# A change to a kernel

A Trainium2 kernel in raw Bass. Each change is traced through the code before it is run; then its result is given, and at the end why.

## The inputs

From the reference program:

~~~python
kernel_name = 'mk_gnn_preln_d2_gnn_r32_4d8591'
~~~

The reference program's inputs, by name, type and shape:

~~~text
x: float32 [50000, 128]
src: int32 [50000]
dst: int32 [50000]
edge_type_130: int32 [50000]
edge_weight: float32 [50000]
L0_gnn_W_in: float32 [128, 128]
L0_gnn_b_in: float32 [128]
L0_gnn_W1: float32 [128, 128]
L0_gnn_att1_src: float32 [4, 32]
L0_gnn_att1_dst: float32 [4, 32]
L0_gnn_bias1: float32 [128]
L0_gnn_W2: float32 [128, 128]
L0_gnn_att2_src: float32 [4, 32]
L0_gnn_att2_dst: float32 [4, 32]
L0_gnn_bias2: float32 [128]
L0_gnn_g1: float32 [128]
L0_gnn_be1: float32 [128]
L0_gnn_g2: float32 [128]
L0_gnn_be2: float32 [128]
L0_gnn_Wo1: float32 [128, 128]
L0_gnn_bo1: float32 [128]
L0_gnn_Wo2: float32 [128, 128]
L0_gnn_bo2: float32 [128]
L0_gnn_w_hop: float32 [128]
L0_gnn_W_out: float32 [128, 128]
L0_gnn_b_out: float32 [128]
L1_gnn_rel_emb: float32 [130, 128]
L1_gnn_neigh_w: float32 [128, 128]
L1_gnn_gamma: float32 [128]
L1_gnn_beta: float32 [128]
~~~

## The kernel

This version passes the check below. Parts that the changes do not touch are left out, as marked.

~~~python
from contextlib import ExitStack
import numpy as np
import concourse.bass as bass
from concourse import mybir
F32 = mybir.dt.float32
I32 = mybir.dt.int32
ALU = mybir.AluOpType
ACT = mybir.ActivationFunctionType
AX = mybir.AxisListType
N = 50000
C = 128
H = 4
D = C // H
A = 4
POOL_SETUP = 14
SL = 3
G = 512
IT = 33
NP = IT * SL * G
OSL = 4
OIT = 25
EC = IT * SL * A
EP = 128 * EC
NULL = EP
GW = C + 2 * H
PW = C + 2 * H
HW = C + 1
CW = 3 * HW + 1
LW = C + 2
# ... lines 30 to 34 left out
class Steps:
    def __init__(self, eng, sem, i=None, per_iteration=0, base=0):
        self.eng, self.sem, self.i, self.per, self.base, self.n = eng, sem, i, per_iteration, base, 0
    def value(self):
        own = self.base + self.n
        return own if self.i is None or isinstance(self.i, int) and self.i == 0 else self.i * self.per + own
# ... lines 41 to 43 left out
    def wait(self):
        self.eng.wait_ge(self.sem, self.value())
# ... lines 46 to 48 left out
class Phase:
    def __init__(self, nc, tag):
        self.nc, self.tag, self.stack, self.used = nc, tag, ExitStack(), []
# ... lines 52 to 55 left out
    def sem(self, name):
        self.used.append(self.nc.alloc_semaphore(f"{self.tag}_{name}"))
        return self.used[-1]
    def clear(self):
        self.nc.clear_and_free_semaphores(self.used)
        self.nc.all_engine_barrier()
    def sems(self, name, n=SL):
        return [self.sem(f"{name}{s}") for s in range(n)]
    def sb(self, name, shape, dt=F32):
        return self.stack.enter_context(self.nc.sbuf_tensor(f"{self.tag}_{name}", shape, dt))
    def sbs(self, name, shape, dt=F32, n=SL):
        return [self.sb(f"{name}{s}", shape, dt) for s in range(n)]
# ... lines 68 to 75 left out
    def __init__(self, eng, sem):
        self.eng, self.sem = eng, sem
    def tick(self):
        self.eng.sem_inc(self.sem, 1)
def rounds(eng, body, turns=IT):
    body(0)
    with eng.Fori(1, turns) as i:
        body(i)
def double_rounds(eng, body):
    body(0, 0)
    body(1, 1)
    with eng.Fori(0, (IT - 3) // 2) as j:
        body(j * 2 + 2, 0)
        body(j * 2 + 3, 1)
# ... lines 90 to 95 stand in the diff
    return v.rearrange("(a n) -> a n", a=1)
VECTORS = ("b_in", "g1", "be1", "g2", "be2", "bo1", "bo2", "gamma", "beta", "w_hop")
WEIGHTS = ("W_in", "Wo1", "Wo2", "W_out", "W1", "W2")
def setup(nc, t, d, r):
    with Phase(nc, "su") as ph:
# ... lines 101 to 122 left out
        dsti = ph.sb("dsti", [128, EC], I32)
        dstf = ph.sb("dstf", [128, EC + 1])
        nd = ph.sb("nd", [128, 1], I32)
# ... lines 126 to 129 left out
        sidx = ph.sb("sidx", [128, EC], I32)
        eidx = ph.sb("eidx", [128, EC], I32)
        nulli = ph.sb("nulli", [128, EC], I32)
# ... lines 133 to 151 left out
        pc = ph.ps("pc")
# ... lines 153 to 164 left out
        def _(sp):
# ... lines 166 to 171 left out
            sp.dma_start(t["last_edge"][0:NP, :].rearrange("(p e) a -> p (e a)", p=128), nulli[:, :]).then_inc(stored, 16)
            for name, lo, w in (("pg", 0, PW), ("pc", PW, CW), ("p1", PW, HW + 1), ("p2", PW, HW + 1), ("pl", PW + CW, LW)):
# ... lines 174 to 180 left out
        def _(pool):
# ... lines 182 to 202 left out
            st.done(nc.gpsimd.iota(r["spare"][:, :], pattern=[[1, 1]], base=EP + 1, channel_multiplier=1))
# ... lines 204 to 213 left out
        def _(pe):
# ... lines 215 to 226 left out
            for k in range(2):
                last = nc.tensor.matmul(pc[:, k * 128:(k + 1) * 128], dfb[:, k, :], ident[:, :], start=True, stop=True)
# ... lines 229 to 243 left out
        def _(dve):
# ... lines 245 to 255 left out
            st.link(v_.tensor_scalar(sidf[:, :], sidf[:, :], float(NP), None, ALU.add))
# ... lines 257 to 278 left out
            st.link(v_.scalar_tensor_tensor(r["carry"][:, :], pc[:, 0:128], dstf[:, EC - 1:EC], ut[:, :],
                                            ALU.is_equal, ALU.mult))
            st.link(v_.scalar_tensor_tensor(r["carry_mask"][:, :], pc[:, 128:256], dstf[:, 0:1], lt[:, :],
# ... lines 282 to 308 left out
def value(eng, v):
    return v if isinstance(v, int) else eng.snap(v)
def node_rows(ap, i, s, slots=SL):
    v = ap.rearrange("(g p a) c -> g p (a c)", p=128, a=A)
    g = i * slots + s
    return v[g] if isinstance(g, int) else v[bass.ds(g, 1)].rearrange("o p f -> (o p) f")
# ... lines 315 to 317 left out
def edge_rows(ap, i, s, lo=0, hi=None):
    v = ap[0:EP, :].rearrange("(p j) c -> p j c", p=128)
# ... lines 320 to 339 left out
def row_norms(nc, st, pace, norms, shift_ready):
# ... lines 341 to 348 left out
    st.link(v_.tensor_scalar(half.bitcast(I32), var.bitcast(I32), 1, None, ALU.logical_shift_right))
    st.link(v_.tensor_scalar(y.bitcast(I32), half.bitcast(I32), -1.0, float(0x5F3759DF), ALU.mult, ALU.add))
    for _ in range(3):
# ... lines 352 to 361 left out
def evacuate(nc, st, g, pg, pt, bias, ed, g_ready):
    st.done(nc.vector.tensor_tensor(g[:, 0:3, :], pg[:, 0:3 * GW].rearrange("p (a c) -> p a c", a=3),
# ... lines 364 to 366 left out
def project(nc, pg, pt, ht, w, g_done):
    for a in range(A):
        o = pg[:, a * GW:(a + 1) * GW] if a < 3 else pt[:, 0:GW]
        last = nc.tensor.matmul(o, ht[:, a * 128:(a + 1) * 128], w[:, :], start=True, stop=True)
    last.then_inc(g_done, 1)
def node_in(nc, t, d, r):
    with Phase(nc, "ni") as ph:
        x_in = ph.sems("x_in")
        idx_in = ph.sems("idx_in")
# ... lines 376 to 382 left out
        gelu_done = ph.sems("gelu_done")
# ... lines 384 to 395 left out
        sidx = ph.sbs("sidx", [128, A], I32)
        eidx = ph.sbs("eidx", [128, A], I32)
        pt = ph.pss("pt")
        pg = ph.pss("pg")
# ... lines 400 to 402 left out
        def _(sp):
            def load_x(i, s):
                sp.dma_start(x[s][:, :, :].rearrange("p a c -> p (a c)"), node_rows(d["x"], i, s)).then_inc(x_in[s], 16)
            def load_idx(i, s):
                sp.dma_start(sidx[s][:, :], edge_columns(t["sidx"], i, s)).then_inc(idx_in[s], 16)
                sp.dma_start(eidx[s][:, :], edge_columns(t["eidx"], i, s)).then_inc(idx_in[s], 16)
            def store(i, s):
                sp.dma_start(node_rows(t["g"], i, s), g[s][:, :, :].rearrange("p a c -> p (a c)")).then_inc(stored[s], 16)
                sp.dma_start(node_rows(t["ed"], i, s), ed[s][:, :, :].rearrange("p a c -> p (a c)")).then_inc(stored[s], 16)
            def body(i):
                seen, used = value(sp, i + 1), value(sp, i * 64 + 64)
                if not isinstance(i, int):
                    before, was = sp.snap(i), sp.snap(i - 1)
                    for s in range(SL):
                        sp.wait_ge(g_ready[s], before)
                        store(was, s)
                for s in range(SL):
                    sp.wait_ge(xn_ready[s], seen)
                    load_x(i + 1, s)
                for s in range(SL):
                    sp.wait_ge(scattered[s], used)
                    load_idx(i + 1, s)
            for s in range(SL):
                load_x(0, s)
                load_idx(0, s)
            body(0)
            with sp.Fori(1, IT - 1) as i:
                body(i)
            for i in (IT - 2, IT - 1):
                for s in range(SL):
                    sp.wait_ge(g_ready[s], i + 1)
                    store(i, s)
# ... lines 435 to 437 left out
        def _(pool):
            pace = Pace(pool, pool_pace)
            def body(i):
                for s in range(SL):
                    pool.wait_ge(idx_in[s], i * 32 + 32)
                    pace.tick()
                    for a in range(A):
                        nc.gpsimd.indirect_dma_start(out=t["last_edge"], out_offset=at(sidx[s][:, a:a + 1]),
                                                     in_=eidx[s][:, a:a + 1], in_offset=None).then_inc(scattered[s], 16)
# ... lines 447 to 450 left out
        def _(dve):
            pace = Pace(dve, dve_pace)
            def body(i):
                st = Steps(dve, step, i, K, 0 if isinstance(i, int) else FIRST - K)
                for s in range(SL):
                    dve.wait_ge(x_in[s], i * 16 + 16)
                    row_stats(nc, st, norms, x[s], s)
                if not isinstance(i, int):
                    for s in range(SL):
                        dve.wait_ge(xn_ready[s], i)
                row_norms(nc, st, pace, norms, shift_ready)
                if not isinstance(i, int):
                    for s in range(SL):
                        dve.wait_ge(g_done[s], i)
                        evacuate(nc, st, g[s], pg[s], pt[s], r["bias1_all"], ed[s], g_ready[s])
            rounds(dve, body)
            st = Steps(dve, step, IT, K, FIRST - K)
            for s in range(SL):
                dve.wait_ge(g_done[s], IT)
                evacuate(nc, st, g[s], pg[s], pt[s], r["bias1_all"], ed[s], g_ready[s])
        @block.tensor
        def _(pe):
            def body(i):
# ... lines 474 to 483 left out
                for s in range(SL):
                    pe.wait_ge(gelu_done[s], i + 1)
                    if not isinstance(i, int):
                        pe.wait_ge(stored[s], i * 32)
                    project(nc, pg[s], pt[s], ht[s], r["W1e"], g_done[s])
            rounds(pe, body)
        @block.scalar
        def _(act):
            def body(i):
                act.wait_ge(shift_ready, i + 1)
                for s in range(SL):
                    if not isinstance(i, int):
                        act.wait_ge(turned[s], i)
                    normalize(nc, norms, xn[s], x[s], s, ACT.Relu, xn_ready[s])
                for s in range(SL):
                    act.wait_ge(turned[s], i + 1)
                    nc.scalar.activation(xt[s][:, :], pt[s][:, :], ACT.Copy).then_inc(xt_ready[s], 1)
                for s in range(SL):
                    act.wait_ge(h_done[s], i + 1)
                    nc.scalar.activation(ht[s][:, :], pt[s][:, :], ACT.Gelu_apprx_tanh,
                                         bias=r["b_in"][:, 0:1]).then_inc(gelu_done[s], 1)
            rounds(act, body)
def fix_index(nc, t, d, r):
    with Phase(nc, "fi") as ph:
        got = ph.sem("got")
        step = ph.sem("dve_step")
        lasti = ph.sb("lasti", [128, 1], I32)
# ... lines 511 to 513 left out
        def _(pool):
            nc.gpsimd.indirect_dma_start(out=lasti[:, :], out_offset=None, in_=t["last_edge"][0:NP, :],
# ... lines 516 to 538 left out
def gat_edges(nc, t, d, r, tag, g_name, ed_name):
    with Phase(nc, tag) as ph:
        idx_in = ph.sems("idx_in")
# ... lines 542 to 548 left out
        srci = ph.sbs("srci", [128, A], I32)
        dsti = ph.sbs("dsti", [128, A], I32)
# ... lines 551 to 562 left out
        def _(sp):
            def load(i, s, js=None):
                sp.dma_start(srci[s][:, :], edge_columns(d["src"], i, s)).then_inc(idx_in[s], 16)
                sp.dma_start(dsti[s][:, :], edge_columns(d["dst"], i, s)).then_inc(idx_in[s], 16)
            def store(i, s):
                sp.dma_start(edge_rows(t["pg"], i, s), out[s][:, :, :]).then_inc(stored[s], 16)
            for s in range(SL):
                load(0, s)
            with sp.Fori(0, IT - 1) as i:
                ready = sp.snap(i + 1)
                for s in range(SL):
                    sp.wait_ge(row_ready[s], ready)
                    load(i + 1, s)
                    store(i, s)
            for s in range(SL):
                sp.wait_ge(row_ready[s], IT)
                store(IT - 1, s)
# ... lines 580 to 582 left out
        def _(pool):
            pace = Pace(pool, ph.sem("pool_pace"))
            def body(i):
                for s in range(SL):
                    if not isinstance(i, int):
                        pool.wait_ge(row_ready[s], i)
                    pool.wait_ge(idx_in[s], i * 32 + 32)
                    pace.tick()
                    for a in range(A):
                        nc.gpsimd.indirect_dma_start(out=rows[s][:, a, :], out_offset=None, in_=t[g_name],
                                                     in_offset=at(srci[s][:, a:a + 1])).then_inc(rows_in[s], 16)
                    for a in range(A):
                        nc.gpsimd.indirect_dma_start(out=edst[s][:, a, :], out_offset=None, in_=t[ed_name],
                                                     in_offset=at(dsti[s][:, a:a + 1])).then_inc(rows_in[s], 16)
# ... lines 597 to 599 left out
            def body(i):
                for s in range(SL):
                    act.wait_ge(arg_ready[s], i + 1)
                    nc.scalar.activation(wts[s][:, :, :, :], arg[s][:, :, :, :], ACT.Exp).then_inc(exp_done[s], 1)
            rounds(act, body)
        @block.vector
        def _(dve):
            v_ = nc.vector
            before = out[SL - 1]
            v_.memset(before[:, A - 1, 0:C + H], 0.0).then_inc(start, 1)
            v_.memset(before[:, A - 1, C + H:PW], -BIG).then_inc(start, 1)
            dve.wait_ge(start, 2)
            def body(i):
                st = Steps(dve, step, i, K)
                for s in range(SL):
# ... lines 615 to 640 left out
                    for a in range(A):
                        was = prev[:, 0:C] if a == 0 else o[:, a - 1, 0:C]
                        st.link(v_.tensor_tensor(tmp[:, :].rearrange("p (h d) -> p h d", h=H),
                                                 was.rearrange("p (h d) -> p h d", h=H),
# ... lines 645 to 655 left out
def softmax_fix(nc, t, d, r, tag, name, heads, width):
    per = C // heads
    sums, tops = C, C + heads
    with Phase(nc, tag) as ph:
# ... lines 660 to 681 left out
        pc = ph.ps("pc")
# ... lines 683 to 685 left out
        def _(pool):
            nc.gpsimd.indirect_dma_start(out=old[:, :], out_offset=None, in_=t[name][0:EP + 1, :],
# ... lines 688 to 693 left out
        def _(pe):
# ... lines 695 to 700 left out
            for h in range(heads):
                nc.tensor.matmul(pc[:, h * per:(h + 1) * per], w[:, h, :], tail[:, h * per:(h + 1) * per], start=True, stop=True)
                last = nc.tensor.matmul(pc[:, C + h:C + h + 1], w[:, h, :], tail[:, sums + h:sums + h + 1], start=True, stop=True)
# ... lines 704 to 711 left out
        def _(dve):
# ... lines 713 to 739 left out
            for lo, n in ((0, C), (sums, heads)):
# ... lines 741 to 745 left out
                st.link(v_.tensor_tensor(cut(t2[:, 0:n]), cut(pc[:, lo:lo + n]), f1, ALU.mult))
# ... lines 747 to 751 left out
def gat_args(nc, st, near, own, sc, arg, arg_ready):
    v_ = nc.vector
    top = near[:, :, C + H:PW]
# ... lines 755 to 759 left out
def gat_weights(nc, st, near, sc, f):
    v_ = nc.vector
    st.link(v_.tensor_tensor(sc[:, 2, :, :], near[:, :, C:C + H], f[:, 0, :, :], ALU.mult))
# ... lines 763 to 767 left out
def gat_mix(nc, st, near, own, sc, s, mixed):
# ... lines 769 to 772 left out
    st.done(v_.tensor_tensor(heads(near), heads(near), over(sc[:, 4, rows, :], D), ALU.mult))
    st.link(v_.tensor_tensor(heads(own), heads(own), over(sc[:, 5, rows, :], D), ALU.mult))
    v_.tensor_tensor(own[:, rows, 0:C], own[:, rows, 0:C], near[:, rows, 0:C], ALU.add).then_inc(mixed, 1)
def gather_rows(nc, out, src, idx, arrived):
    for a in range(A):
        nc.gpsimd.indirect_dma_start(out=out[:, a, :], out_offset=None, in_=src, in_offset=at(idx[:, a:a + 1])).then_inc(arrived, 16)
def gat_nodes(nc, t, d, r, layer):
    own_rows, gain, shift = (("g", "g1", "be1"), ("g2", "g2", "be2"))[layer - 1]
    project_next = layer == 1
    with Phase(nc, f"gn{layer}") as ph:
        own_in = ph.sems("own_in")
        idx_in = ph.sems("idx_in")
        near_in = ph.sems("near_in")
        step = ph.sem("dve_step")
        arg_ready = ph.sem("arg_ready")
        exp_done = ph.sem("exp_done")
        shift_ready = ph.sem("shift_ready")
        mixed = ph.sems("mixed")
        gelu_done = ph.sems("gelu_done")
        xn_ready = ph.sems("xn_ready")
        turned = ph.sems("turned")
        ht_ready = ph.sems("ht_ready")
        g_done = ph.sems("g_done")
        g_ready = ph.sems("g_ready")
        stored = ph.sems("stored")
        dve_pace = ph.sem("dve_pace")
# ... lines 799 to 805 stand in the diff
        y = ph.sbs("y", [128, A, C])
        norms = norm_tiles(ph)
        ht = ph.sbs("ht", [128, G])
        g = ph.sbs("g", [128, A, GW])
        ed = ph.sbs("ed", [128, A, H])
        pt = ph.pss("pt")
        pg = ph.pss("pg")
        block = ph.block()
        FIRST = NORM_STEPS + 10 + SL * 2
        K = FIRST + 2 * SL * project_next
# ... lines 816 to 823 stand in the diff
                if project_next:
                    sp.dma_start(node_rows(t["g2"], i, s), g[s][:, :, :].rearrange("p a c -> p (a c)")).then_inc(stored[s], 16)
                    sp.dma_start(node_rows(t["ed2"], i, s), ed[s][:, :, :].rearrange("p a c -> p (a c)")).then_inc(stored[s], 16)
# ... lines 827 to 855 stand in the diff
        def _(pool):
            pace = Pace(pool, pool_pace)
            def body(i, b):
                for s in range(SL):
                    pool.wait_ge(idx_in[s], i * 16 + 16)
# ... lines 861 to 867 stand in the diff
            pace = Pace(dve, dve_pace)
            def body(i, b):
                st = Steps(dve, step, i, K, FIRST - K if later(i) else 0)
                for s in range(SL):
                    dve.wait_ge(own_in[s], i * 16 + 16)
                for s in range(SL):
                    dve.wait_ge(near_in[s], i * 64 + 64)
                gat_args(nc, st, near[b], own, sc, arg, arg_ready)
                dve.wait_ge(exp_done, i + 1)
                gat_weights(nc, st, near[b], sc, f)
                for s in range(SL):
                    gat_mix(nc, st, near[b], own, sc, s, mixed[s])
                if project_next and later(i):
                    for s in range(SL):
                        dve.wait_ge(g_done[s], i)
                        evacuate(nc, st, g[s], pg[s], pt[s], r["bias2_all"], ed[s], g_ready[s])
                for s in range(SL):
                    dve.wait_ge(gelu_done[s], i + 1)
                    row_stats(nc, st, norms, y[s], s)
                row_norms(nc, st, pace, norms, shift_ready)
                assert st.n == (K if later(i) else FIRST), st.n
            double_rounds(dve, body)
            if project_next:
                st = Steps(dve, step, IT, K, FIRST - K)
                for s in range(SL):
                    dve.wait_ge(g_done[s], IT)
                    evacuate(nc, st, g[s], pg[s], pt[s], r["bias2_all"], ed[s], g_ready[s])
        @block.tensor
        def _(pe):
            def body(i):
# ... lines 898 to 906 left out
                for s in range(SL):
# ... lines 908 to 910 left out
                    project(nc, pg[s], pt[s], ht[s], r["W2e"], g_done[s])
            rounds(pe, body)
        @block.scalar
        def _(act):
            def body(i):
                act.wait_ge(arg_ready, i + 1)
                nc.scalar.activation(f[:, :, :, :], arg[:, :, :, :], ACT.Exp).then_inc(exp_done, 1)
                for s in range(SL):
# ... lines 919 to 921 left out
                    nc.scalar.activation(y[s][:, :, :], own[:, s * A:s * A + A, 0:C], ACT.Gelu_apprx_tanh).then_inc(gelu_done[s], 1)
# ... lines 923 to 932 left out
def ode_nodes(nc, t, d, r):
    with Phase(nc, "od") as ph:
# ... lines 935 to 953 left out
        srci = ph.sbs("srci", [128, A], I32, OSL)
        look = ph.sbs("look", [128, A], I32, OSL)
# ... lines 956 to 979 left out
            def body(i):
                for beat in range(MM):
                    for s in range(OSL):
                        stage(i, beat, s)
# ... lines 984 to 988 left out
        def _(sp):
# ... lines 990 to 995 left out
            def store(i, s):
                sp.dma_start(node_rows(t["h"], i, s, OSL), h[s][:, :, :].rearrange("p a c -> p (a c)")).then_inc(stored[s], 16)
            def body(i):
                turn, product, looked = value(sp, i + 1), value(sp, i * MM + 1), value(sp, i * 64 + 64)
# ... lines 1000 to 1003 left out
                if not isinstance(i, int):
                    before, was = sp.snap(i), sp.snap(i - 1)
                    for s in range(OSL):
                        sp.wait_ge(h_ready[s], before)
                        store(was, s)
# ... lines 1009 to 1016 left out
            with sp.Fori(1, OIT - 1) as i:
                body(i)
            for s in range(OSL):
                sp.wait_ge(h_ready[s], OIT - 1)
                store(OIT - 2, s)
# ... lines 1022 to 1024 left out
            for s in range(OSL):
                sp.wait_ge(h_ready[s], OIT)
                store(OIT - 1, s)
# ... lines 1028 to 1031 left out
        def _(pool):
            pace = Pace(pool, pool_pace)
            def look_up(i, e):
# ... lines 1035 to 1040 left out
                nc.gpsimd.indirect_dma_start(out=look[s][:, a:a + 1], out_offset=None, in_=t["last_edge"][0:NP, :],
# ... lines 1042 to 1059 left out
        def _(dve):
# ... lines 1061 to 1069 left out
            def middle(turn, s, n):
# ... lines 1071 to 1073 left out
                before = tk[0][s] if n == 0 else ut[s]
                v_.scalar_tensor_tensor(v[s][:, :], tt[s][:, :], 2.0, before[:, :], ALU.mult, ALU.add).then_inc(v_ready[s], 1)
# ... lines 1076 to 1166 left out
def hop_edges(nc, t, d, r, k):
    source, index, width = ((t["h"], d["src"], HW), (t["p1"][0:EP + 1, :], t["src_edge"], HW + 1),
                            (t["p2"][0:EP + 1, :], t["src_edge"], HW + 1))[k - 1]
    stores = 1 if k == 3 else 2
    with Phase(nc, f"h{k}") as ph:
        idx_in = ph.sems("idx_in")
# ... lines 1173 to 1178 left out
        idx = ph.sbs("idx", [128, A], I32)
# ... lines 1180 to 1186 left out
        def _(sp):
            def load(i, s):
                sp.dma_start(idx[s][:, :], edge_columns(index, i, s)).then_inc(idx_in[s], 16)
            def store(i, s):
                lo = (k - 1) * HW
                if k < 3:
                    sp.dma_start(edge_rows(t[f"p{k}"], i, s), out[s][:, :, :]).then_inc(stored[s], 16)
                    sp.dma_start(edge_rows(t["pc"], i, s, lo, lo + HW), out[s][:, :, 0:HW]).then_inc(stored[s], 16)
                else:
                    sp.dma_start(edge_rows(t["pc"], i, s, lo, CW), out[s][:, :, :]).then_inc(stored[s], 16)
            for s in range(SL):
                load(0, s)
            with sp.Fori(0, IT - 1) as i:
                ready = sp.snap(i + 1)
                for s in range(SL):
                    sp.wait_ge(row_ready[s], ready)
                    load(i + 1, s)
                    store(i, s)
            for s in range(SL):
                sp.wait_ge(row_ready[s], IT)
                store(IT - 1, s)
# ... lines 1208 to 1210 left out
        def _(pool):
            pace = Pace(pool, pool_pace)
            def body(i):
                for s in range(SL):
                    if not isinstance(i, int):
                        pool.wait_ge(row_ready[s], i)
                    pool.wait_ge(idx_in[s], i * 16 + 16)
                    pace.tick()
                    gather_rows(nc, rows[s], source, idx[s], rows_in[s])
            rounds(pool, body)
        @block.vector
        def _(dve):
# ... lines 1223 to 1225 left out
            def body(i):
                st = Steps(dve, step, i, K)
                for s in range(SL):
# ... lines 1229 to 1241 left out
                    for a in range(A):
                        was = prev[:, 0:HW] if a == 0 else o[:, a - 1, 0:HW]
                        ins = v_.scalar_tensor_tensor(o[:, a, 0:HW], was, same[:, a:a + 1], v[:, a, 0:HW], ALU.mult, ALU.add)
# ... lines 1245 to 1252 left out
def hop_fix(nc, t, d, r, k):
    name, width = (("p1", HW + 1), ("p2", HW + 1), ("pc", CW))[k - 1]
    with Phase(nc, f"hf{k}") as ph:
# ... lines 1256 to 1261 left out
        pc = ph.ps("pc")
        block = ph.block()
        @block.tensor
        def _(pe):
            nc.tensor.matmul(pc[:, 0:HW + 1], r["carry"][:, :], r["tail"][:, 0:HW + 1], start=True, stop=True).then_inc(summed, 1)
        @block.gpsimd
        def _(pool):
            nc.gpsimd.indirect_dma_start(out=old[:, :], out_offset=None, in_=t[name][0:EP + 1, :],
# ... lines 1270 to 1275 left out
        def _(dve):
# ... lines 1277 to 1281 left out
            st.link(v_.tensor_copy(carried[:, lo:lo + HW + 1], pc[:, 0:HW + 1]))
            dve.wait_ge(got, 16)
            part = carried[:, lo:lo + HW + 1] if k < 3 else carried[:, :]
            v_.tensor_tensor(old[:, :], old[:, :], part, ALU.add).then_inc(fixed, 1)
def hop_nodes(nc, t, d, r):
    with Phase(nc, "hn") as ph:
        own_in = ph.sems("own_in")
        x_in = ph.sems("x_in")
        idx_in = ph.sems("idx_in")
        near_in = ph.sems("near_in")
        step = ph.sem("dve_step")
        arg_ready = ph.sems("arg_ready")
        exp_done = ph.sems("exp_done")
        weighted = ph.sems("weighted")
        agg_done = ph.sems("agg_done")
        agg_ready = ph.sems("agg_ready")
        o_done = ph.sems("o_done")
        x1_ready = ph.sems("x1_ready")
        shift_ready = ph.sem("shift_ready")
        h2_ready = ph.sems("h2_ready")
        x1_stored = ph.sems("x1_stored")
        h2_stored = ph.sems("h2_stored")
        dve_pace = ph.sem("dve_pace")
        pool_pace = ph.sem("pool_pace")
# ... lines 1306 to 1312 stand in the diff
        arg = ph.sbs("arg", [128, A, 4])
        w = ph.sbs("w", [128, A, 4])
        agt = ph.sbs("agt", [128, G])
        x1 = ph.sbs("x1", [128, A, C])
# ... lines 1317 to 1319 left out
        pt = ph.pss("pt")
        po = ph.pss("po")
        block = ph.block()
        FIRST = 24 * SL
# ... lines 1324 to 1331 stand in the diff
                sp.dma_start(x[s][:, :, :].rearrange("p a c -> p (a c)"), node_rows(d["x"], i, s)).then_inc(x_in[s], 16)
            def store_x1(i, s):
# ... lines 1334 to 1364 stand in the diff
            for s in range(SL):
                sp.wait_ge(h2_ready[s], IT)
                store_h2(IT - 1, s)
            for s in range(SL):
                sp.wait_ge(x1_stored[s], IT * 16)
                sp.wait_ge(h2_stored[s], IT * 16)
        @block.gpsimd
        def _(pool):
            pace = Pace(pool, pool_pace)
            def body(i, b):
                for s in range(SL):
                    pool.wait_ge(idx_in[s], i * 16 + 16)
# ... lines 1377 to 1383 stand in the diff
            pace = Pace(dve, dve_pace)
            v_ = nc.vector
            def residual(st, i, s):
                dve.wait_ge(o_done[s], i)
                dve.wait_ge(x_in[s], i * 16)
                v_.tensor_tensor(x1[s][:, :, :], po[s][:, :].rearrange("p (a c) -> p a c", a=A), x[s][:, :, :],
                                 ALU.add).then_inc(x1_ready[s], 1)
                dve.wait_ge(x1_ready[s], i)
                row_stats(nc, st, norms, x1[s], s)
            def body(i, b):
                st = Steps(dve, step, i, K, FIRST - K if later(i) else 0)
                for s in range(SL):
                    dve.wait_ge(own_in[s], i * 16 + 16)
                    dve.wait_ge(near_in[s], i * 64 + 64)
                    st.done(v_.tensor_copy(sc[s][:, :, 0], own[s][:, :, C]))
                    st.link(v_.tensor_scalar(rc[s][:, :], near[b][s][:, :, 3 * HW], 1.0, None, ALU.max))
                    st.link(v_.reciprocal(rc[s][:, :], rc[s][:, :]))
                    dots = near[b][s][:, :, 0:3 * HW].rearrange("p a (k c) -> p a k c", k=3)[:, :, :, C]
                    rc3 = rc[s][:, :].unsqueeze(2).broadcast_to([128, A, 3])
                    st.link(v_.tensor_tensor(sc[s][:, :, 1:4], dots, rc3, ALU.mult))
                    st.link(v_.tensor_reduce(top[s][:, :], sc[s][:, :, :], AX.X, ALU.max))
                    v_.tensor_tensor(arg[s][:, :, :], sc[s][:, :, :], top[s][:, :].unsqueeze(2).broadcast_to([128, A, 4]),
                                     ALU.subtract).then_inc(arg_ready[s], 1)
                    if later(i):
# ... lines 1408 to 1419 left out
                    for a in range(A):
                        for k in range(4):
                            v = own[s][:, a, 0:C] if k == 0 else near[b][s][:, a, (k - 1) * HW:(k - 1) * HW + C]
# ... lines 1423 to 1427 left out
                assert st.n == (K if later(i) else FIRST), st.n
            double_rounds(dve, body)
# ... lines 1430 to 1462 left out
            def body(i):
                for s in range(SL):
                    act.wait_ge(arg_ready[s], i + 1)
                    nc.scalar.activation(w[s][:, :, :], arg[s][:, :, :], ACT.Exp).then_inc(exp_done[s], 1)
                    if s == SL - 1 and not isinstance(i, int):
                        hidden(i)
                    act.wait_ge(agg_done[s], i + 1)
                    if s == SL - 1 and not isinstance(i, int):
                        for q in range(SL):
                            act.wait_ge(h2_stored[q], i * 16)
                    nc.scalar.activation(agt[s][:, :], pt[s][:, :], ACT.Copy).then_inc(agg_ready[s], 1)
            rounds(act, body)
            hidden(IT)
def relation_edges(nc, t, d, r):
    with Phase(nc, "re") as ph:
        idx_in = ph.sems("idx_in")
# ... lines 1479 to 1489 left out
        srci = ph.sbs("srci", [128, A], I32)
        dsti = ph.sbs("dsti", [128, A], I32)
        rel = ph.sbs("rel", [128, G], I32)
# ... lines 1493 to 1506 left out
        def _(sp):
            def load(i, s):
                sp.dma_start(srci[s][:, :], edge_columns(d["src"], i, s)).then_inc(idx_in[s], 16)
                sp.dma_start(dsti[s][:, :], edge_columns(d["dst"], i, s)).then_inc(idx_in[s], 16)
# ... lines 1511 to 1515 left out
            def store(i, s):
                sp.dma_start(edge_rows(t["pl"], i, s), out[s][:, :, :]).then_inc(stored[s], 16)
            for s in range(SL):
                load(0, s)
            with sp.Fori(0, IT - 1) as i:
                ready = sp.snap(i + 1)
                for s in range(SL):
                    sp.wait_ge(row_ready[s], ready)
                    load(i + 1, s)
                    store(i, s)
            for s in range(SL):
                sp.wait_ge(row_ready[s], IT)
                store(IT - 1, s)
# ... lines 1529 to 1531 left out
        def _(pool):
            pace = Pace(pool, pool_pace)
            def body(i):
                for s in range(SL):
                    if not isinstance(i, int):
                        pool.wait_ge(row_ready[s], i)
                    pool.wait_ge(idx_in[s], i * 32 + 32)
                    pace.tick()
                    gather_rows(nc, hs[s], t["h2"], srci[s], rows_in[s])
                    gather_rows(nc, hd[s], t["h2"], dsti[s], rows_in[s])
# ... lines 1542 to 1544 left out
            def body(i):
                for s in range(SL):
                    pe.wait_ge(hot_ready[s], i * 2 + 2)
                    for a in range(A):
                        o, c = pr[s][:, a * 128:(a + 1) * 128], slice(a * 128, (a + 1) * 128)
                        nc.tensor.matmul(o, hot_a[s][:, c], r["rel_a"][:, :], start=True, stop=False)
                        last = nc.tensor.matmul(o, hot_b[s][:, c], r["rel_b"][:, :], start=False, stop=True)
                    last.then_inc(rel_done[s], 1)
# ... lines 1553 to 1555 left out
            def body(i):
                for s in range(SL):
                    act.wait_ge(arg_ready[s], i + 1)
                    nc.scalar.activation(wts[s][:, :, :], arg[s][:, :, :], ACT.Exp).then_inc(exp_done[s], 1)
            rounds(act, body)
        @block.vector
        def _(dve):
# ... lines 1563 to 1566 left out
            def body(i):
# ... lines 1568 to 1573 left out
                for s in range(SL):
# ... lines 1575 to 1593 left out
                    for a in range(A):
                        was = prev[:, 0:C] if a == 0 else o[:, a - 1, 0:C]
                        ins = v_.scalar_tensor_tensor(o[:, a, 0:C], was, keep[:, a:a + 1], comp[s][:, a, :], ALU.mult, ALU.add)
# ... lines 1597 to 1604 left out
def norm_nodes(nc, t, d, r):
    with Phase(nc, "nn") as ph:
        idx_in = ph.sems("idx_in")
        near_in = ph.sems("near_in")
# ... lines 1609 to 1621 left out
        idx = ph.sbs("idx", [128, A], I32)
        near = ph.sbs("near", [128, A, LW])
# ... lines 1624 to 1636 left out
        def _(sp):
            def load(i, s):
                sp.dma_start(idx[s][:, :], node_rows(t["last_edge"][0:NP, :], i, s)).then_inc(idx_in[s], 16)
            def store(i, s):
                g = i * SL + s
                o = t["ht"][g] if isinstance(g, int) else t["ht"][bass.ds(g, 1)].rearrange("o p f -> (o p) f")
                sp.dma_start(o, ht[s][:, :]).then_inc(stored[s], 16)
            for s in range(SL):
                load(0, s)
            with sp.Fori(0, IT - 1) as i:
                done = sp.snap(i + 1)
# ... lines 1648 to 1650 left out
                for s in range(SL):
                    sp.wait_ge(h_ready[s], done)
                    store(i, s)
            for s in range(SL):
                sp.wait_ge(h_ready[s], IT)
                store(IT - 1, s)
# ... lines 1657 to 1659 left out
        def _(pool):
            pace = Pace(pool, pool_pace)
            def body(i):
                for s in range(SL):
                    pool.wait_ge(idx_in[s], i * 16 + 16)
                    if not isinstance(i, int):
                        pool.wait_ge(turned[s], i)
                    pace.tick()
                    gather_rows(nc, near[s], t["pl"][0:EP + 1, :], idx[s], near_in[s])
# ... lines 1669 to 1672 left out
        def _(dve):
            pace = Pace(dve, dve_pace)
            v_ = nc.vector
            def body(i):
                st = Steps(dve, step, i, K)
                for s in range(SL):
                    dve.wait_ge(near_in[s], i * 64 + 64)
                    st.link(v_.reciprocal(rs[s][:, :], near[s][:, :, C]))
                    v_.tensor_tensor(near[s][:, :, 0:C], near[s][:, :, 0:C], rs[s][:, :].unsqueeze(2).broadcast_to([128, A, C]),
# ... lines 1682 to 1690 left out
            grow = NP / N
# ... lines 1692 to 1703 left out
        def _(pe):
            def body(i):
                for s in range(SL):
                    pe.wait_ge(divided[s], i + 1)
                    if not isinstance(i, int):
                        pe.wait_ge(nt_ready[s], i)
                    for a in range(A):
                        last = nc.tensor.transpose(pt[s][:, a * 128:(a + 1) * 128], near[s][:, a, 0:C], r["ident"][:, :])
                    last.then_inc(turned[s], 1)
                for s in range(SL):
                    pe.wait_ge(nt_ready[s], i + 1)
                    if not isinstance(i, int):
                        pe.wait_ge(h_ready[s], i)
                    nc.tensor.matmul(po[s][:, :], r["neigh_w"][:, :], nt[s][:, :], start=True, stop=True).then_inc(h_done[s], 1)
# ... lines 1718 to 1720 left out
            def body(i):
                for s in range(SL):
                    act.wait_ge(turned[s], i + 1)
                    nc.scalar.activation(nt[s][:, :], pt[s][:, :], ACT.Copy).then_inc(nt_ready[s], 1)
                for s in range(SL):
                    act.wait_ge(h_done[s], i + 1)
                    if not isinstance(i, int):
                        act.wait_ge(stored[s], i * 16)
                        act.wait_ge(stats_done[s], i)
                    nc.scalar.activation(ht[s][:, :], po[s][:, :], ACT.Copy).then_inc(h_ready[s], 1)
            rounds(act, body)
def out_nodes(nc, t, d, r, out):
    with Phase(nc, "on") as ph:
# ... lines 1734 to 1746 left out
        def _(sp):
# ... lines 1748 to 1751 left out
            def load_x(i, s):
                sp.dma_start(x1[s][:, :], node_rows(t["x1"], i, s)).then_inc(x_in[s], 16)
# ... lines 1754 to 1756 left out
            with sp.Fori(0, IT - 1) as i:
                done = sp.snap(i + 1)
# ... lines 1759 to 1764 left out
        def _(act):
            def body(i):
                for s in range(SL):
                    act.wait_ge(h_in[s], i * 16 + 16)
                    if not isinstance(i, int):
                        act.wait_ge(turned[s], i)
                    nc.scalar.activation(th[s][:, :], ht[s][:, :], ACT.Tanh, bias=r["bn_shift"][:, 0:1],
                                         scale=r["bn_scale"][:, 0:1]).then_inc(tanh_done[s], 1)
                for s in range(SL):
                    act.wait_ge(o_ready[s], i + 1)
                    act.dma_start(node_rows(out, i, s), o[s][:, :]).then_inc(stored[s], 16)
# ... lines 1776 to 1780 left out
            def body(i):
                for s in range(SL):
                    pe.wait_ge(tanh_done[s], i + 1)
                    if not isinstance(i, int):
                        pe.wait_ge(o_ready[s], i)
                    for a in range(A):
                        last = nc.tensor.transpose(pt[s][:, a * 128:(a + 1) * 128], th[s][:, a * 128:(a + 1) * 128], r["ident"][:, :])
                    last.then_inc(turned[s], 1)
# ... lines 1789 to 1791 left out
            def body(i):
                for s in range(SL):
                    dve.wait_ge(turned[s], i + 1)
                    dve.wait_ge(x_in[s], i * 16 + 16)
                    if not isinstance(i, int):
                        dve.wait_ge(stored[s], i * 16)
                    nc.vector.tensor_tensor(o[s][:, :], pt[s][:, :], x1[s][:, :], ALU.add).then_inc(o_ready[s], 1)
            rounds(dve, body)
def build(nc, d, out, upto=99):
# ... lines 1801 to 1803 left out
    dram("g", (NP, GW))
    dram("ed", (NP, H))
    dram("g2", (NP, GW))
    dram("ed2", (NP, H))
    dram("pg", (EP + 129, PW))
    dram("p1", (EP + 129, HW + 1))
    dram("p2", (EP + 129, HW + 1))
    dram("pc", (EP + 129, CW))
    dram("pl", (EP + 129, LW))
    dram("h", (OIT * OSL * G, HW))
    dram("x1", (NP, C))
    dram("h2", (NP, C))
    dram("ht", (IT * SL, 128, G))
    dram("y0", (OIT * OSL, 128, G))
    dram("last_edge", (NP + EP, 1), I32)
    dram("src_edge", (128, OIT * OSL * A), I32)
    dram("sidx", (128, EC), I32)
    dram("eidx", (128, EC), I32)
    with ExitStack() as stack, nc.allow_non_contiguous_dma(reason="one word for each partition"):
# ... lines 1823 to 1829 left out
        for k in ("pid", "low", "spare", "dfirst", "fix_get", "fix_put"):
            keep(k, [128, 1], I32)
# ... lines 1832 to 1848 left out
def phases(nc, t, d, r, out, upto):
# ... lines 1850 to 1857 left out
    softmax_fix(nc, t, d, r, "gf1", "pg", H, PW)
# ... lines 1859 to 1862 left out
    softmax_fix(nc, t, d, r, "gf2", "pg", H, PW)
# ... lines 1864 to 1889 left out
def lay_out(inputs):
    def edges(name, fill):
        return np.concatenate([np.asarray(inputs[name]), np.full(EP - N, fill, np.int32)]).reshape(128, EC)
    x = np.asarray(inputs["x"])
    more = np.full((128, OIT * OSL * A - EC), N, np.int32)
    arrays = {"x": np.concatenate([x, np.zeros((NP - N, C), x.dtype)]),
              "src": np.concatenate([edges("src", N), more], axis=1), "dst": edges("dst", N)}
# ... lines 1897 to 1900 left out
def kernel(**inputs):
# ... lines 1902 to 1907 left out
    out = nc.dram_tensor("out_0", (NP, C), F32, kind="ExternalOutput").ap()
# ... lines 1909 to 1911 left out
~~~

## The check

Each version is built for the chip and then run in the instruction-level simulator with its race detector on. The run must end, and the outputs must be finite and agree with the reference within bounds. A version can fail by a data race, a semaphore race, a deadlock, NaN or inf, wrong values, a read of memory that it has not written, or a refusal by the build. The simulator fills memory that was never written with NaN and refuses most reads of bytes that still belong to an earlier tile.

## Change 1, to the kernel above

~~~diff
--- before.py
+++ after.py
@@ -90,6 +90,8 @@
     body(IT - 1, 0)
 def later(i, n=1):
     return not isinstance(i, int) or i >= n
+def final(i):
+    return isinstance(i, int) and i == IT - 1
 def col(v):
     return v.rearrange("(p a) -> p a", a=1)
 def row(v):
@@ -799,7 +801,7 @@
         pool_pace = ph.sem("pool_pace")
         own = ph.sb("own", [128, SL * A, GW])
         near = ph.sbs("near", [128, SL * A, PW], n=2)
-        idx = ph.sbs("idx", [128, A], I32)
+        idx = [ph.sbs(f"idx{b}_", [128, A], I32) for b in range(2)]
         sc = ph.sb("sc", [128, 6, SL * A, H])
         arg = ph.sb("arg", [128, 2, SL * A, H])
         f = ph.sb("f", [128, 2, SL * A, H])
@@ -816,8 +818,8 @@
         STORES = 32 if project_next else 16
         @block.sync
         def _(sp):
-            def load_idx(i, s):
-                sp.dma_start(idx[s][:, :], node_rows(t["last_edge"][0:NP, :], i, s)).then_inc(idx_in[s], 16)
+            def load_idx(i, b, s):
+                sp.dma_start(idx[b][s][:, :], node_rows(t["last_edge"][0:NP, :], i, s)).then_inc(idx_in[s], 16)
             def load_own(i, s):
                 sp.dma_start(own[:, s * A:s * A + A, :].rearrange("p a c -> p (a c)"), node_rows(t[own_rows], i, s)).then_inc(own_in[s], 16)
             def store(i, s):
@@ -827,29 +829,28 @@
                 else:
                     sp.dma_start(turned_rows(t["y0"], i, s), ht[s][:, :]).then_inc(stored[s], 16)
             result = g_ready if project_next else ht_ready
-            def body(i):
-                gathered, used = value(sp, i * 64 + 64), value(sp, i + 1)
-                for s in range(SL):
-                    sp.wait_ge(near_in[s], gathered)
-                    load_idx(i + 1, s)
-                if not isinstance(i, int):
-                    before, was = sp.snap(i), sp.snap(i - 1)
-                    for s in range(SL):
+            def body(i, b):
+                gathered, used, before, was = (value(sp, v) for v in (i * 64, i + 1, i, i - 1))
+                for s in range(SL):
+                    if later(i) and not final(i):
+                        sp.wait_ge(near_in[s], gathered)
+                        load_idx(i + 1, 1 - b, s)
+                for s in range(SL):
+                    if later(i):
                         sp.wait_ge(result[s], before)
                         store(was, s)
                 for s in range(SL):
-                    sp.wait_ge(gelu_done[s], used)
-                    load_own(i + 1, s)
-            for s in range(SL):
-                load_idx(0, s)
+                    if not final(i):
+                        sp.wait_ge(gelu_done[s], used)
+                        load_own(i + 1, s)
+            for s in range(SL):
+                load_idx(0, 0, s)
+                load_idx(1, 1, s)
                 load_own(0, s)
-            body(0)
-            with sp.Fori(1, IT - 1) as i:
-                body(i)
-            for i in (IT - 2, IT - 1):
-                for s in range(SL):
-                    sp.wait_ge(result[s], i + 1)
-                    store(i, s)
+            double_rounds(sp, body)
+            for s in range(SL):
+                sp.wait_ge(result[s], IT)
+                store(IT - 1, s)
             for s in range(SL):
                 sp.wait_ge(stored[s], IT * STORES)
         @block.gpsimd
@@ -861,7 +862,7 @@
                     if later(i, 2):
                         pool.wait_ge(mixed[s], i - 1)
                     pace.tick()
-                    gather_rows(nc, near[b][:, s * A:s * A + A, :], t["pg"][0:EP + 1, :], idx[s], near_in[s])
+                    gather_rows(nc, near[b][:, s * A:s * A + A, :], t["pg"][0:EP + 1, :], idx[b][s], near_in[s])
             double_rounds(pool, body)
         @block.vector
         def _(dve):
@@ -1306,7 +1307,7 @@
         own = ph.sbs("own", [128, A, HW])
         x = ph.sbs("x", [128, A, C])
         near = [ph.sbs(f"near{b}_", [128, A, CW]) for b in range(2)]
-        idx = ph.sbs("idx", [128, A], I32)
+        idx = [ph.sbs(f"idx{b}_", [128, A], I32) for b in range(2)]
         rc = ph.sbs("rc", [128, A])
         sc = ph.sbs("sc", [128, A, 4])
         top = ph.sbs("top", [128, A])
@@ -1324,8 +1325,8 @@
         K = FIRST + NORM_STEPS
         @block.sync
         def _(sp):
-            def load_idx(i, s):
-                sp.dma_start(idx[s][:, :], node_rows(t["last_edge"][0:NP, :], i, s)).then_inc(idx_in[s], 16)
+            def load_idx(i, b, s):
+                sp.dma_start(idx[b][s][:, :], node_rows(t["last_edge"][0:NP, :], i, s)).then_inc(idx_in[s], 16)
             def load_own(i, s):
                 sp.dma_start(own[s][:, :, :].rearrange("p a c -> p (a c)"), node_rows(t["h"], i, s)).then_inc(own_in[s], 16)
             def load_x(i, s):
@@ -1334,31 +1335,30 @@
                 sp.dma_start(node_rows(t["x1"], i, s), x1[s][:, :, :].rearrange("p a c -> p (a c)")).then_inc(x1_stored[s], 16)
             def store_h2(i, s):
                 sp.dma_start(node_rows(t["h2"], i, s), h2[s][:, :, :].rearrange("p a c -> p (a c)")).then_inc(h2_stored[s], 16)
-            def body(i, more=True):
-                gathered, used = value(sp, i * 64 + 64), value(sp, i + 1)
-                before, was = (0, 0) if isinstance(i, int) and i == 0 else (value(sp, i), value(sp, i - 1))
-                for s in range(SL):
-                    if not isinstance(i, int) or i > 0:
+            def body(i, b):
+                gathered, used, before, was = (value(sp, v) for v in (i * 64, i + 1, i, i - 1))
+                for s in range(SL):
+                    if later(i) and not final(i):
+                        sp.wait_ge(near_in[s], gathered)
+                        load_idx(i + 1, 1 - b, s)
+                for s in range(SL):
+                    if later(i):
                         sp.wait_ge(x1_ready[s], before)
                         store_x1(was, s)
                         load_x(i, s)
-                    if more:
-                        sp.wait_ge(near_in[s], gathered)
-                        load_idx(i + 1, s)
+                    if not final(i):
                         sp.wait_ge(weighted[s], used)
                         load_own(i + 1, s)
-                if not isinstance(i, int) or i > 0:
+                if later(i):
                     for s in range(SL):
                         sp.wait_ge(h2_ready[s], before)
                         store_h2(was, s)
             for s in range(SL):
-                load_idx(0, s)
+                load_idx(0, 0, s)
+                load_idx(1, 1, s)
                 load_own(0, s)
                 load_x(0, s)
-            body(0)
-            with sp.Fori(1, IT - 1) as i:
-                body(i)
-            body(IT - 1, more=False)
+            double_rounds(sp, body)
             for s in range(SL):
                 sp.wait_ge(x1_ready[s], IT)
                 store_x1(IT - 1, s)
@@ -1377,7 +1377,7 @@
                     if later(i, 2):
                         pool.wait_ge(weighted[s], i - 1)
                     pace.tick()
-                    gather_rows(nc, near[b][s], t["pc"][0:EP + 1, :], idx[s], near_in[s])
+                    gather_rows(nc, near[b][s], t["pc"][0:EP + 1, :], idx[b][s], near_in[s])
             double_rounds(pool, body)
         @block.vector
         def _(dve):
~~~

### Trace

1. The diff, hunk by hunk.
 - Helper `final(i)`: true for the integer `IT - 1` = 32.
 - `gat_nodes` tiles: `idx` goes from three [128, 4] I32 tiles to two sets of three, `idx[b][s]`.
 - `gat_nodes` sync `load_idx(i, b, s)`: writes `idx[b][s]` and still increments `idx_in[s]` by 16.
 - `gat_nodes` sync body: indices 0 and 1 are loaded before the loop; trip i waits `near_in[s]` for `i * 64` instead of `i * 64 + 64`, then loads i+1 into set 1-b. The driver becomes `double_rounds`, and the tail stores only trip 32.
 - `gat_nodes` gather: reads `idx[b][s]`.
 - `hop_nodes`: the same four edits, with `store_x1`, `load_x`, `load_own` and `store_h2` kept.

2. Loop cover. `double_rounds` runs 0 and 1, then j = 0..14 gives i = 2..31, then `body(IT - 1, 0)` runs 32. Every b equals i mod 2. Index loads: 0 and 1 up front, then trips 1..31 load 2..32, which is 33 per slot. Trip 0 loads none because `later(0)` is false; trip 32 loads none because `final(32)` is true. Own loads: 0 up front, then trips 0..31 load 1..32. Stores: trips 1..32 store 0..31 and the tail stores 32, matching `stored[s], IT * STORES`. At i = 0, `was` is -1 and `gathered` is 0, but both uses sit behind `later(i)`. The counts balance.

3. Names and first reads. Gather 0 reads `idx[0][s]`, written by `load_idx(0, 0, s)`; gather 1 reads `idx[1][s]`, written by `load_idx(1, 1, s)`; gather 2 reads `idx[0][s]`, written in trip 1 with 1-b = 0. The set names `idx0_`, `idx1_` do not collide. Growth is three tiles of 16 bytes of data per partition in each phase. Every read set has a writer under its name.

4. Can the sync engine hang? In trip i it waits for gather i-1, whose index was loaded in trip i-2 or up front, and which the pool issues after its own wait for `mixed[s] >= i - 2`, which needs own rows loaded earlier. It then waits `result[s] >= i`, produced during vector trip i or before it, which needs own rows no later than rows i, loaded in trip i-1. `gelu_done[s] >= i + 1` needs near rows i, whose index was loaded in trip i-1. In `hop_nodes`, `x1_ready[s] >= i` and `weighted[s] >= i + 1` have the same reach, and `load_x(i, s)` still follows `x1_ready`. No cycle appears in the printed lines.

5. Question: which increments can meet the wait on `idx_in[s]`? The pool waits `pool.wait_ge(idx_in[s], i * 16 + 16)`, so 16 for trip 0. The prologue issues `load_idx(0, 0, s)` and `load_idx(1, 1, s)` back to back, each `.then_inc(idx_in[s], 16)`, with no wait between them. Both are in flight and the semaphore can reach 32. By the Trainium skill's DMA page, a DMA's 16 is made of increments from engines that finish independently, and with two DMAs in flight on one semaphore a wait for the first one's total can pass on the second's early increments. The two loads have the same shape and issuing engine, but completion is not FIFO per issuing engine. So the value 16 does not prove that load 0 has landed, and gather 0 may read `idx[0][s]` while it is still being written.

6. Was that closed before the change? The old `load_idx(i + 1, s)` stood after `sp.wait_ge(near_in[s], gathered)` with gathered = i*64+64. Gather i follows the pool's wait on `idx_in[s]`, so load i was complete before load i+1 was issued. Only one index load per slot was outstanding. The new prologue drops that chain for loads 0 and 1.

7. Question: is `near_in[s]` still unambiguous? The removed wait also kept gathers apart: the index for i+1 was loaded only once all four gathers of i had counted, so gather i+1 was issued after gather i had completed. Now trace the start. Pool trip 0 issues four gathers per slot into `near[0]`, 64 on `near_in[s]`. Pool trip 1 waits `idx_in[s] >= 32`, already possible, and `later(1, 2)` is false, so no wait on `mixed`. It issues four more gathers into `near[1]` on the same `near_in[s]`. The vector engine waits `dve.wait_ge(near_in[s], i * 64 + 64)`, that is 64, while up to 128 may arrive from eight gathers. `pace.tick()` only increments a semaphore and is no wait. The value 64 can be, for instance, part of gather 0 and part of gather 1.

8. A middle trip, i = 10. Sync waits `near_in[s] >= 640`, meant as gathers 0..9, then loads index 11 into `idx[1][s]`, which gather 9 reads. Gather 10 may already be in flight: its index was loaded in trip 9, and its pool wait is `mixed[s] >= 9`, which covers gathers only through 8. So 640 can be met by increments of gather 10 while a gather of trip 9 is outstanding. The overwrite of `idx[1][s]` is then unordered with gather 9's read of it. The ambiguity recurs through the loop, not only at the start.

9. Could one issuing queue order the gathers? By the same DMA page, two DMAs through one engine and queue are not ordered in their writes, and the 16 engines are not ordered with each other. Program order on the pool therefore does not close step 7.

10. `hop_nodes` repeats it: the prologue issues `load_idx(0, 0, s)` and `load_idx(1, 1, s)` on one `idx_in[s]`, and the gather's only other wait is `weighted[s] >= i - 1` from trip 2 on. Its vector wait `near_in[s], i * 64 + 64` has the same two sources. `gat_nodes` comes earlier, so the fault is met there first.

11. Other semaphores: `own_in[s]` keeps one load outstanding, since `load_own(i + 1)` follows `gelu_done[s] >= i + 1`, which depends on own rows i. `x_in[s]` likewise follows `x1_ready`. The stores use the same `result` counts as before. These stay clean.

12. Weighing. Loop counts, buffers and progress hold. The fault is shared completion semaphores with two transfers in flight: `idx_in[s]` at the first wait for 16, then `near_in[s]` at 64. That structure is present on every schedule, while the data overlaps that follow from it (reads of `idx`, `near`) depend on timing. The forecast is a semaphore race in `gat_nodes`, with a data race as the nearest alternative report.

Verdict before the run: it fails with a semaphore race (chance of passing: 8 in 100).

### Result

The version failed with a semaphore race.

~~~text
SemaphoreRace: Pool (I-2233) waits for semaphore $103 gn1_idx_in0 >= 16, which can be met by SP (I-1990) (incremented it to 16) and also by SP (I-1991) (incremented it to 32): on hardware the wait may pass after either.
~~~

## Trying a fix

Step 5 found it: the message's `gn1_idx_in0 >= 16` is the pool's trip 0 wait, and SP's I-1990 and I-1991 match prologue loads 0 and 1. Repair needs one completion semaphore per index set and per near buffer, also for steps 7, 8 and 10.

~~~diff
--- before.py
+++ after.py
@@ -784,6 +784,6 @@
     with Phase(nc, f"gn{layer}") as ph:
         own_in = ph.sems("own_in")
-        idx_in = ph.sems("idx_in")
-        near_in = ph.sems("near_in")
+        idx_in = [ph.sems(f"idx_in{b}_") for b in range(2)]
+        near_in = [ph.sems(f"near_in{b}_") for b in range(2)]
         step = ph.sem("dve_step")
         arg_ready = ph.sem("arg_ready")
@@ -820,5 +820,5 @@
         def _(sp):
             def load_idx(i, b, s):
-                sp.dma_start(idx[b][s][:, :], node_rows(t["last_edge"][0:NP, :], i, s)).then_inc(idx_in[s], 16)
+                sp.dma_start(idx[b][s][:, :], node_rows(t["last_edge"][0:NP, :], i, s)).then_inc(idx_in[b][s], 16)
             def load_own(i, s):
                 sp.dma_start(own[:, s * A:s * A + A, :].rearrange("p a c -> p (a c)"), node_rows(t[own_rows], i, s)).then_inc(own_in[s], 16)
@@ -831,8 +831,8 @@
             result = g_ready if project_next else ht_ready
             def body(i, b):
-                gathered, used, before, was = (value(sp, v) for v in (i * 64, i + 1, i, i - 1))
+                gathered, used, before, was = (value(sp, v) for v in (i * 32 + 32 * b, i + 1, i, i - 1))
                 for s in range(SL):
                     if later(i) and not final(i):
-                        sp.wait_ge(near_in[s], gathered)
+                        sp.wait_ge(near_in[1 - b][s], gathered)
                         load_idx(i + 1, 1 - b, s)
                 for s in range(SL):
@@ -859,9 +859,9 @@
             def body(i, b):
                 for s in range(SL):
-                    pool.wait_ge(idx_in[s], i * 16 + 16)
+                    pool.wait_ge(idx_in[b][s], i * 8 + (16 - 8 * b))
                     if later(i, 2):
                         pool.wait_ge(mixed[s], i - 1)
                     pace.tick()
-                    gather_rows(nc, near[b][:, s * A:s * A + A, :], t["pg"][0:EP + 1, :], idx[b][s], near_in[s])
+                    gather_rows(nc, near[b][:, s * A:s * A + A, :], t["pg"][0:EP + 1, :], idx[b][s], near_in[b][s])
             double_rounds(pool, body)
         @block.vector
@@ -873,5 +873,5 @@
                     dve.wait_ge(own_in[s], i * 16 + 16)
                 for s in range(SL):
-                    dve.wait_ge(near_in[s], i * 64 + 64)
+                    dve.wait_ge(near_in[b][s], i * 32 + (64 - 32 * b))
                 gat_args(nc, st, near[b], own, sc, arg, arg_ready)
                 dve.wait_ge(exp_done, i + 1)
@@ -1289,6 +1289,6 @@
         own_in = ph.sems("own_in")
         x_in = ph.sems("x_in")
-        idx_in = ph.sems("idx_in")
-        near_in = ph.sems("near_in")
+        idx_in = [ph.sems(f"idx_in{b}_") for b in range(2)]
+        near_in = [ph.sems(f"near_in{b}_") for b in range(2)]
         step = ph.sem("dve_step")
         arg_ready = ph.sems("arg_ready")
@@ -1327,5 +1327,5 @@
         def _(sp):
             def load_idx(i, b, s):
-                sp.dma_start(idx[b][s][:, :], node_rows(t["last_edge"][0:NP, :], i, s)).then_inc(idx_in[s], 16)
+                sp.dma_start(idx[b][s][:, :], node_rows(t["last_edge"][0:NP, :], i, s)).then_inc(idx_in[b][s], 16)
             def load_own(i, s):
                 sp.dma_start(own[s][:, :, :].rearrange("p a c -> p (a c)"), node_rows(t["h"], i, s)).then_inc(own_in[s], 16)
@@ -1337,8 +1337,8 @@
                 sp.dma_start(node_rows(t["h2"], i, s), h2[s][:, :, :].rearrange("p a c -> p (a c)")).then_inc(h2_stored[s], 16)
             def body(i, b):
-                gathered, used, before, was = (value(sp, v) for v in (i * 64, i + 1, i, i - 1))
+                gathered, used, before, was = (value(sp, v) for v in (i * 32 + 32 * b, i + 1, i, i - 1))
                 for s in range(SL):
                     if later(i) and not final(i):
-                        sp.wait_ge(near_in[s], gathered)
+                        sp.wait_ge(near_in[1 - b][s], gathered)
                         load_idx(i + 1, 1 - b, s)
                 for s in range(SL):
@@ -1374,9 +1374,9 @@
             def body(i, b):
                 for s in range(SL):
-                    pool.wait_ge(idx_in[s], i * 16 + 16)
+                    pool.wait_ge(idx_in[b][s], i * 8 + (16 - 8 * b))
                     if later(i, 2):
                         pool.wait_ge(weighted[s], i - 1)
                     pace.tick()
-                    gather_rows(nc, near[b][s], t["pc"][0:EP + 1, :], idx[b][s], near_in[s])
+                    gather_rows(nc, near[b][s], t["pc"][0:EP + 1, :], idx[b][s], near_in[b][s])
             double_rounds(pool, body)
         @block.vector
@@ -1395,5 +1395,5 @@
                 for s in range(SL):
                     dve.wait_ge(own_in[s], i * 16 + 16)
-                    dve.wait_ge(near_in[s], i * 64 + 64)
+                    dve.wait_ge(near_in[b][s], i * 32 + (64 - 32 * b))
                     st.done(v_.tensor_copy(sc[s][:, :, 0], own[s][:, :, C]))
                     st.link(v_.tensor_scalar(rc[s][:, :], near[b][s][:, :, 3 * HW], 1.0, None, ALU.max))
~~~

Trip i+2 reuses a parity's semaphores only after SP has seen gather i complete and DVE has passed its wait, through `mixed` or `weighted`. Counts give 16 and 64 at trips 0 and 1, then 32 and 128 at trips 2 and 3. SP's `i * 32 + 32 * b` names gather i-1. Risks are six more semaphores per phase, a use of the old lists in a left-out line, and a hidden ordering fault. None outweighs the closed chain. Chance of passing: 88 in 100.

The patched version passed the check.

The run confirms the whole patch: no race, no hang and outputs within bounds, in the simulator only, as the patched version was not run on a chip. It does not test the `gat_nodes` and `hop_nodes` hunks, or the `idx_in` and `near_in` splits, one by one. The patch cures the fault and keeps the double buffer and its overlap, at the price of six semaphores per phase. The increment of `weighted` in `hop_nodes` stands in left-out lines, so there the part of the chain that goes through `weighted` is supported by the passing run and not by the printed code.

## Why change 1 failed

The rule that decides the case is the one the Trainium skill's DMA page gives: two DMAs in flight on one semaphore can together fill the count meant for the first, so on a chip the gather could read an index tile that has not fully landed. Before the change, `sp.wait_ge(near_in[s], gathered)` with i*64+64 kept load i+1 behind gather i, and so behind load i.

The trace in hindsight. The forecast was right, and steps 5 and 6 decided it: two loads with no order between them, and the protection that the change removed.

The failing run stopped at `idx_in` in `gn1`, so no run reported the ambiguity of `near_in` (steps 7 and 8) or the same pattern in `hop_nodes` (step 10). The code supports them. At i = 10 the wait for 640 could count increments of gather 10. In the patched version that wait is for 320 on `near_in[1 - b][s]`, which is gathers 1, 3, 5, 7 and 9 at 64 each, and gather 11 cannot be issued before it, since its index load follows the wait.

To carry over. When a prefetch goes from one buffer to two, check that no completion semaphore has two DMAs in flight while a wait asks for only the first one's count. Do this for the prefetch loads and for the gathers that the removed wait used to keep apart.
